# A change to a kernel

A Trainium2 kernel in Tile for eight cores. Each change is traced through the code before it is run; then its result is given, and at the end why.

## The inputs

From the reference program:

~~~python
kernel_name = 'mk_flamingo_gated_d1_seqx_r2_d42bd2'
~~~

The reference program's inputs, by name, type and shape, before any split over the cores:

~~~text
x: bfloat16 [8, 224, 512]
ctx_1024: bfloat16 [8, 750, 512]
g_xattn: bfloat16 [1]
g_ffn: bfloat16 [1]
L0_xattn_Wq: bfloat16 [512, 512]
L0_xattn_Wkv: bfloat16 [512, 1024]
L0_xattn_Wout: bfloat16 [512, 512]
L0_xattn_gm: bfloat16 [512]
L0_xattn_bm: bfloat16 [512]
L0_xattn_gl: bfloat16 [512]
L0_xattn_bl: bfloat16 [512]
L0_ffn_W_fc: bfloat16 [2048, 512]
L0_ffn_W_proj: bfloat16 [512, 2048]
~~~

## The kernel

This version passes the check below. Lines that stand in the diff are not repeated here, as marked.

~~~python
# ... lines 1 to 5 stand in the diff
ALU = mybir.AluOpType
ACTF = mybir.ActivationFunctionType
# ... lines 8 to 18 stand in the diff
    core = ("core_a", "core_b", "hbm")
# ... lines 20 to 27 stand in the diff
    def count(y):
        mem, n = f(0.0), 0
        for _ in range(5):
            reset = f(1.0) if mem - f(1.0) > 0 else f(0.0)
            mem = f(f(f(0.9) * mem) + y) - reset * f(1.0)
            n += int(mem - f(1.0) > 0)
        return n
    out = []
    for k in range(5):
        lo, hi = f(0.0), f(4.0)
        while True:
            mid = f((np.float64(lo) + np.float64(hi)) / 2)
            if mid == lo or mid == hi:
                break
            if count(mid) <= k:
                lo = mid
            else:
# ... lines 45 to 277 stand in the diff
~~~

## The check

Each version is built for the chip and then run in the instruction-level simulator with its race detector on. The run must end, and the outputs must be finite and agree with the reference within bounds. A version can fail by a data race, a semaphore race, a deadlock, NaN or inf, wrong values, a read of memory that it has not written, or a refusal by the build. The simulator fills memory that was never written with NaN and refuses most reads of bytes that still belong to an earlier tile. Tile gives a tile its slot at its first write; tiles of one tag take their slots in the order in which the code first writes them, while other ready work may be reordered; a deadlock over slots is found when the kernel is built.

## Change 1, to the kernel above

~~~diff
--- before.py
+++ after.py
@@ -1,5 +1,6 @@
 import numpy as np
 from concourse import mybir
+from concourse.libnrt import PhysicalAddress, get_dma_mask_from_physical, logical_to_physical_core_id
 F32 = mybir.dt.float32
 F16 = mybir.dt.float16
 BF16 = mybir.dt.bfloat16
@@ -8,11 +9,10 @@
 AX = mybir.AxisListType
 B, NQ, NC, D = 8, 224, 750, 512
 NK = NC + NQ
-NKP = 976
-KH = 487
-JT, JW = 8, 122
+JT = 8
+LASTK = NK - 7 * 128
 H, DH = 8, 64
-IT, IW = 2, 112
+QO, QW = (0, 128), (128, 96)
 FF = 2048
 EPS = 1e-5
 def input_shard_spec():
@@ -20,8 +20,6 @@
     return {
         "x": (core, None, None),
         "ctx_1024": (core, None, None),
-        "L0_ffn_W_fc": (core, None),
-        "L0_ffn_W_proj": (None, core),
     }
 def _spike_thresholds():
     f = np.float32
@@ -45,233 +43,412 @@
                 hi = mid
         out.append(float(lo))
     return out
+ORDER = """
+    warm st0 gm st1 r0 sx r1 cn0 st23 tc01 tc00 ec03 cn1 rx ec01 ec02:D tc11 ec00:D tc10 ec13:D ec12 v0
+    st45 r23 ec11 ec10 v1 lat r45 gl cn2 tl0 ev1 cn3 tl1 el1:D tc21 wf3 el0 cn4 tc20 cn5 el3 el2:D tc31
+    ec23 ec22:D tc30 ec21:D ec33 ec20:D ka1 ec31 ec32:D wf2 ec30:D kb1 kc1 q0 ek1:D wp2 q1 eq0:D s11
+    eq1:D wp1 ka0 mx110 kb0 kc0 mx111 ex110 wf0 ex111 s10 mx100 ek0 ka2 wp3 kb2 mx101 ex100 kc2 ex101 s00
+    wf1 mx000 ek2 ka3 kb3 mx001 ex000 kc3 tp10 ex001 s21 mx210 ek3 tp11 s01 mx211 ex210 wp0 mx010 ex211
+    v2 mx011 ex010 v3 tp21 ex011 s31 mx310 ev3 v4 tp01 mx311 ex310 v5 tp00 ex311 s20 ev5 mx200 v6 tp31
+    mx201 ex200 v7 evx s30 ev7:D ex201 mx300 tp20 pv21 mx301 pv01 ex300 pv31 ex301 pv11 no11 pv00 no01
+    tp30 pv10 pot1 eo1:D no00 wo1 pv20 x11 sf1 pv30 rf1 no10 pot0 xn1 eo0:D xt1 wo0 et1:D fc01 x10 fc11
+    sf0 re01 fc21 sq01 rf0 re11 sq11 fc31 re21 xn0 py00 sq21 re31 xt0 py01 sq31 et0 py02 py03 fc20 lg0
+    fc00 re20 sq20 py13 re00 fc10 lg1 py23 re10 sq00 fc30 lg2 pa0 re30 py33 sq30 sq10 pa1 lg3 pa2 pa3 pb0
+    lfa pb1 pb2 pb3 lfb
+"""
 def kernel(tc, ins, outs):
     nc = tc.nc
     x_d = ins["x"][0]
     ctx_d = ins["ctx_1024"][0]
     out_d = outs[0]
     thr = _spike_thresholds()
+    ET = mybir.EngineType
+    V, S, G, T = nc.vector, nc.scalar, nc.gpsimd, nc.tensor
     import contextlib
     with contextlib.ExitStack() as st:
         cp = st.enter_context(tc.sbuf_pool(name="const", bufs=1))
         wk = st.enter_context(tc.sbuf_pool(name="work", bufs=1))
-        ps = st.enter_context(tc.psum_pool(name="ps", bufs=2))
-        xin = cp.tile([IW, IT, D], BF16, name="xin")
-        for t in range(IT):
-            nc.sync.dma_start(out=xin[:, t, :], in_=x_d[t * IW:(t + 1) * IW, :])
+        ps = st.enter_context(tc.psum_pool(name="ps", bufs=1))
+        def psum(shape, dt, name):
+            return ps.tile(shape, dt, name=name, tag="U", bufs=4)
+        xin = cp.tile([128, 2, D], BF16, name="xin")
         cin = cp.tile([128, 6, D], BF16, name="cin")
-        for t in range(6):
-            r = min(128, NC - t * 128)
-            nc.sync.dma_start(out=cin[:r, t, :], in_=ctx_d[t * 128:t * 128 + r, :])
         gb = cp.tile([128, 4, 4], BF16, name="gb")
-        for i, k in enumerate(["gm", "bm", "gl", "bl"]):
+        gates = cp.tile([128, 2], BF16, name="gates")
+        wq = cp.tile([128, 4, D], BF16, name="wq")
+        wk_ = cp.tile([128, 4, D], BF16, name="wk_")
+        wv = cp.tile([128, 4, D], BF16, name="wv")
+        wout = cp.tile([128, 4, D], BF16, name="wout")
+        wfcT = cp.tile([128, 4, FF], BF16, name="wfcT")
+        wpjT = cp.tile([128, FF // 128, D], BF16, name="wpjT")
+        kv_r = ins["L0_xattn_Wkv"].rearrange("(c p) e -> p c e", p=128)
+        def load_vec(i, k):
             nc.scalar.dma_start(out=gb[:, i, :], in_=ins["L0_xattn_" + k].rearrange("(c p) -> p c", p=128))
-        gates = cp.tile([128, 2], BF16, name="gates")
-        nc.scalar.dma_start(out=gates[:, 0:1], in_=ins["g_xattn"].rearrange("(a b) -> a b", a=1).broadcast_to((128, 1)))
-        nc.scalar.dma_start(out=gates[:, 1:2], in_=ins["g_ffn"].rearrange("(a b) -> a b", a=1).broadcast_to((128, 1)))
-        wq = cp.tile([128, 4, D], BF16, name="wq")
-        nc.scalar.dma_start(out=wq[:], in_=ins["L0_xattn_Wq"].rearrange("(c p) e -> p c e", p=128))
-        wfc = cp.tile([128, 2, D], BF16, name="wfc")
-        nc.scalar.dma_start(out=wfc[:], in_=ins["L0_ffn_W_fc"].rearrange("(t p) d -> p t d", p=128))
-        wpj = cp.tile([128, 4, 256], BF16, name="wpj")
-        nc.scalar.dma_start(out=wpj[:], in_=ins["L0_ffn_W_proj"].rearrange("(c p) f -> p c f", p=128))
-        wkv = cp.tile([128, 4, 2 * D], BF16, name="wkv")
-        nc.scalar.dma_start(out=wkv[:], in_=ins["L0_xattn_Wkv"].rearrange("(c p) e -> p c e", p=128))
-        wout = cp.tile([128, 4, D], BF16, name="wout")
-        nc.scalar.dma_start(out=wout[:], in_=ins["L0_xattn_Wout"].rearrange("(c p) e -> p c e", p=128))
+        nc.sync.dma_start(out=cin[:, 0, :], in_=ctx_d[0:128, :])
+        load_vec(0, "gm")
+        nc.sync.dma_start(out=cin[:, 1, :], in_=ctx_d[128:256, :])
+        load_vec(1, "bm")
+        nc.sync.dma_start(out=xin[:, 0, :], in_=x_d[0:128, :])
+        nc.sync.dma_start(out=xin[:96, 1, :], in_=x_d[128:224, :])
+        nc.sync.dma_start(out=cin[:, 2:4, :], in_=ctx_d[256:512, :].rearrange("(t p) d -> p t d", p=128))
+        nc.sync.dma_start(out=wv[:], in_=kv_r[:, :, D:2 * D])
+        nc.sync.dma_start(out=cin[:, 4, :], in_=ctx_d[512:640, :])
+        nc.sync.dma_start(out=cin[:110, 5, :], in_=ctx_d[640:750, :])
+        nc.sync.dma_start(out=wk_[:], in_=kv_r[:, :, 0:D])
+        nc.sync.dma_start(out=wq[:], in_=ins["L0_xattn_Wq"].rearrange("(c p) e -> p c e", p=128))
+        nc.sync.dma_start(out=gates[:, 0:1], in_=ins["g_xattn"].rearrange("(a b) -> a b", a=1).broadcast_to((128, 1)))
+        nc.sync.dma_start(out=gates[:, 1:2], in_=ins["g_ffn"].rearrange("(a b) -> a b", a=1).broadcast_to((128, 1)))
+        nc.sync.dma_start(out=wout[:], in_=ins["L0_xattn_Wout"].rearrange("(c p) e -> p c e", p=128))
         ident = cp.tile([128, 128], F16, name="ident")
-        nc.gpsimd.memset(ident[:], 1.0)
-        nc.gpsimd.affine_select(out=ident[:], in_=ident[:], compare_op=ALU.is_equal, fill=0.0, base=0,
-                                pattern=[[-1, 128]], channel_multiplier=1)
-        identb = cp.tile([128, 128], BF16, name="identb")
-        nc.gpsimd.tensor_copy(identb[:], ident[:])
-        sel = cp.tile([8, 8, DH], F16, name="sel")
-        nc.gpsimd.memset(sel[:], 1.0)
-        nc.gpsimd.affine_select(out=sel[:], in_=sel[:], compare_op=ALU.is_equal, fill=0.0, base=0,
-                                pattern=[[-1, 8], [0, DH]], channel_multiplier=1)
-        mhalf = cp.tile([128, 8], F32, name="mhalf")
-        nc.gpsimd.memset(mhalf[:], -0.5)
-        gbf = cp.tile([128, 4, 4], F32, name="gbf")
-        nc.gpsimd.tensor_copy(gbf[:], gb[:])
+        G.memset(ident[:], 1.0)
+        G.affine_select(out=ident[:], in_=ident[:], compare_op=ALU.is_equal, fill=0.0, base=0,
+                        pattern=[[-1, 128]], channel_multiplier=1)
+        mhalf = cp.tile([128, 2], F32, name="mhalf")
+        G.memset(mhalf[:], -0.5)
+        mv = {}
+        for n, w in (("0", 1), ("1", 1), ("23", 2), ("45", 2)):
+            mv[n] = wk.tile([128, w, 2], F32, name="mv" + n)
+            G.memset(mv[n][:], 1.0)
+        xs = wk.tile([128, 2, 2], F32, name="xs")
+        G.memset(xs[:], float(D))
+        mvf = [wk.tile([128, 2], F32, name=f"mvf{it}") for it in range(2)]
+        G.memset(mvf[1][:], 1.0)
+        kT = cp.tile([128, 4, NK], F16, name="kT")
+        v = cp.tile([128, JT, H, DH + 1], F16, name="v")
+        G.memset(v[:, :, :, DH:DH + 1], 1.0)
+        pexp = [cp.tile([128, 2, 1024], F16, name=f"pexp{i}") for i in range(4)]
+        for t_ in pexp:
+            G.memset(t_[:, :, NK:1024], 0.0)
+        pT = [[cp.tile([128, 2 * JT * QW[it] + 128 - QW[it]], F16, name=f"pT{it}_{p_}") for p_ in range(4)]
+              for it in range(2)]
+        for p_ in range(4):
+            G.memset(pT[1][p_][:, 2 * 768:2 * 768 + 32], 0.0)
+        negm = [cp.tile([128, H], F32, name=f"negm{it}") for it in range(2)]
+        gbt = cp.tile([128, 4, 4], F32, name="gbt")
+        lat = wk.tile([128, 2, D], F16, name="lat")
+        junk = wk.tile([128, D], BF16, name="junk")
+        lnT = cp.tile([128, 4, NK], F16, name="lnT")
+        cn = wk.tile([128, 6, D], F16, name="cn")
+        qT = cp.tile([128, 4, NQ], F16, name="qT")
         tg = cp.tile([128, 2], F32, name="tg")
-        nc.scalar.activation(tg[:], gates[:], ACTF.Tanh)
         tg5 = cp.tile([128, 1], F32, name="tg5")
-        nc.gpsimd.tensor_scalar(tg5[:], tg[:, 1:2], 0.2, None, ALU.mult)
-        wmine = cp.tile([128, 2048], BF16, name="wmine")
-        pw = ps.tile([128, 4, 256], BF16, name="pw", tag="mm")
-        for c in range(4):
+        o16 = [cp.tile([128, H, DH], F16, name=f"o16_{it}") for it in range(2)]
+        oT = [wk.tile([128, 4, QW[it]], F16, name=f"oT{it}") for it in range(2)]
+        x1 = [cp.tile([128, D], F32, name=f"x1_{it}") for it in range(2)]
+        xn = [cp.tile([128, D], F16, name=f"xn{it}") for it in range(2)]
+        xnT = [cp.tile([128, 4, QW[it]], F16, name=f"xnT{it}") for it in range(2)]
+        hT = [cp.tile([128, 16, QW[it]], BF16, name=f"hT{it}") for it in range(2)]
+        xout = [cp.tile([128, D], BF16, name=f"xout{it}") for it in range(2)]
+        rs_ = {}
+        pt = {}
+        CT = {0: ("0", 0), 1: ("1", 0), 2: ("23", 0), 3: ("23", 1), 4: ("45", 0), 5: ("45", 1)}
+        GR = [[0], [1], [2, 3], [4, 5]]
+        def rows(k):
+            return min(128, NC - k * 128)
+        def copy(dve, dst, src):
+            if dve:
+                V.tensor_copy(dst, src)
+            else:
+                S.activation(dst, src, ACTF.Copy)
+        def affine(dve, dst, src, i, c):
+            if dve:
+                V.tensor_scalar(dst, src, gbt[:, i, c:c + 1], gbt[:, i + 1, c:c + 1], ALU.mult, ALU.add)
+            else:
+                S.activation(dst, src, ACTF.Identity, scale=gbt[:, i, c:c + 1], bias=gbt[:, i + 1, c:c + 1])
+        def warm(n):
+            p = psum([128, 512], F32, "pwarm")
+            for _ in range(n):
+                T.matmul(p[:, 0:128], lhsT=ident[:], rhs=ident[:], start=True, stop=True)
+        def stats(*jobs):
+            s6 = []
+            for m, src, r in jobs:
+                s6.append(wk.tile([128, 6], F32, name=f"s6_{len(names)}"))
+                names.append(0)
+                V.bn_stats(s6[-1][:r], src)
+            for (m, src, r), s_ in zip(jobs, s6):
+                V.bn_aggr(m, s_[:r])
+        names = []
+        def rstd(name, var, w):
+            r = wk.tile([128, w], F32, name="r" + name)
+            G.tensor_scalar(r[:], var, 1.0, EPS, ALU.mult, ALU.add)
+            G.tensor_tensor(r[:], r[:], mhalf[:, 0:w], ALU.pow)
+            rs_[name] = r
+        def st_(a, dve):
+            stats(*[(mv[a][:rows(k), CT[k][1], :], cin[:rows(k), k, :], rows(k)) for k in map(int, a)])
+        def sx(a, dve):
             for t in range(2):
-                nc.tensor.transpose(pw[:, c, t * 128:(t + 1) * 128], wfc[:, t, c * 128:(c + 1) * 128], identb[:])
-        nc.vector.tensor_copy(wmine[:, 0:1024], pw[:].rearrange("p a b -> p (a b)"))
-        pw2 = ps.tile([128, 2, 512], BF16, name="pw2", tag="mm")
-        for t in range(2):
+                w = QW[t]
+                S.activation(junk[:w], xin[:w, t, :], ACTF.Copy, accum_out=xs[:w, 0, t:t + 1])
+                S.activation(junk[:w], xin[:w, t, :], ACTF.Square, accum_out=xs[:w, 1, t:t + 1])
+        def rx(a, dve):
+            nm = wk.tile([128, 2], F32, name="nmx")
+            m2 = wk.tile([128, 2], F32, name="m2x")
+            r = wk.tile([128, 2], F32, name="rx")
+            G.tensor_scalar(nm[:], xs[:, 0, :], -1.0 / D, 0.0, ALU.mult, ALU.add)
+            G.tensor_scalar(r[:], xs[:, 1, :], (1.0 + EPS) / D, EPS * EPS, ALU.mult, ALU.add)
+            G.tensor_scalar(m2[:], nm[:], 1.0 + EPS, 0.0, ALU.mult, ALU.add)
+            G.tensor_tensor(m2[:], m2[:], nm[:], ALU.mult)
+            G.tensor_tensor(r[:], r[:], m2[:], ALU.subtract)
+            G.tensor_tensor(r[:], r[:], mhalf[:], ALU.pow)
+            rs_["x"], rs_["nmx"] = r, nm
+        def r_(a, dve):
+            if a[0] == "f":
+                rstd(a, mvf[int(a[1])][:, 1:2], 1)
+            else:
+                rstd(a, mv[a][:, :, 1], len(a))
+        def lat_(a, dve):
+            for t in range(2):
+                V.tensor_scalar(lat[:QW[t], t, :], xin[:QW[t], t, :], rs_["nmx"][:QW[t], t:t + 1], rs_["x"][:QW[t], t:t + 1],
+                                ALU.add, ALU.mult)
+        def cn_(a, dve):
+            k = int(a)
+            m, t = CT[k]
+            rr = rows(k)
+            V.tensor_scalar(cn[:rr, k, :], cin[:rr, k, :], mv[m][:rr, t, 0:1], rs_[m][:rr, t:t + 1], ALU.subtract, ALU.mult)
+        def gm(a, dve):
+            V.tensor_copy(gbt[:, 0:2, :], gb[:, 0:2, :])
+        def gl(a, dve):
+            V.tensor_copy(gbt[:, 2:4, :], gb[:, 2:4, :])
+        def tl(a, dve):
+            p = pt["tl" + a] = psum([128, 2, NQ], F16, "plt")
+            for cc in range(2):
+                c = 2 * int(a) + cc
+                for t in range(2):
+                    T.transpose(p[:, cc, QO[t]:QO[t] + QW[t]], lat[:QW[t], t, c * 128:(c + 1) * 128], ident[:QW[t], :QW[t]])
+        def el(a, dve):
+            c = int(a)
+            affine(dve, lnT[:, c, NC:NK], pt[f"tl{c // 2}"][:, c % 2, :], 2, c)
+        def tc_(a, dve):
+            g, c2 = int(a[0]), int(a[1])
+            p = pt["tc" + a] = psum([128, 2, 256], F16, "pct")
+            for cc in range(2):
+                c, n = 2 * c2 + cc, 0
+                for k in GR[g]:
+                    rr = rows(k)
+                    T.transpose(p[:, cc, n:n + rr], cn[:rr, k, c * 128:(c + 1) * 128], ident[:rr, :rr])
+                    n += rr
+        def ec(a, dve):
+            g, c = int(a[0]), int(a[1])
+            n, o = sum(rows(k) for k in GR[g]), GR[g][0] * 128
+            affine(dve, lnT[:, c, o:o + n], pt[f"tc{g}{c // 2}"][:, c % 2, :n], 0, c)
+        def q_(a, dve):
+            p = pt["q" + a] = psum([128, 2, 512], F32, "pq")
+            for mm_ in range(2):
+                m = int(a) * 2 + mm_
+                for c in range(4):
+                    T.matmul(p[:, mm_, 0:NQ], lhsT=wq[:, c, m * 128:(m + 1) * 128], rhs=lnT[:, c, NC:NK],
+                             start=(c == 0), stop=(c == 3))
+        def eq(a, dve):
+            m = 2 * int(a)
+            if dve:
+                V.tensor_scalar(qT[:, m:m + 2, :], pt["q" + a][:, :, 0:NQ], 8.0, None, ALU.mult)
+            else:
+                S.activation(qT[:, m:m + 2, :], pt["q" + a][:, :, 0:NQ], ACTF.Copy, scale=8.0)
+        def k_(part, m, dve):
+            if part == 0:
+                pt[f"k{m}"] = psum([128, 1024], F32, "pk")
+            a, b = ((0, 256), (256, 512), (512, NK))[part]
             for c in range(4):
-                nc.tensor.transpose(pw2[:, t, c * 128:(c + 1) * 128], wpj[:, c, t * 128:(t + 1) * 128], identb[:])
-        nc.vector.tensor_copy(wmine[:, 1024:2048], pw2[:].rearrange("p a b -> p (a b)"))
-        wall = cp.tile([128, 8, 2048], BF16, name="wall")
-        with tc.collective(replica_groups=[list(range(8))], shared_outs=[wall[:]], sems=1) as cc:
-            (recv,) = cc.sems
-            inc = cc.remote_dma_broadcast_einops(wall[:], wmine[:], remote_sem=recv, repeat="R p f -> S p R f")
-            cc.wait_inc(recv, inc, acquire=[wall[:]])
-        lnT = cp.tile([128, 4, NKP], F16, name="lnT")
-        nc.gpsimd.memset(lnT[:, :, NK:NKP], 0.0)
-        def stats(src, rows, name):
-            s6 = wk.tile([128, 6], F32, name="s6" + name)
-            nc.vector.bn_stats(s6[:rows], src)
-            mv = wk.tile([128, 2], F32, name="mv" + name)
-            nc.vector.bn_aggr(mv[:rows], s6[:rows])
-            return mv
-        def rstd(mv, rows, a, b, name):
-            r = wk.tile([128, 1], F32, name="r" + name)
-            nc.gpsimd.tensor_scalar(r[:rows], mv[:rows, 1:2], a, b, ALU.mult, ALU.add)
-            nc.gpsimd.tensor_tensor(r[:rows], r[:rows], mhalf[:rows, 0:1], ALU.pow)
-            return r
-        lat = wk.tile([128, IT, D], F16, name="lat")
-        for t in range(IT):
-            mv = stats(xin[:, t, :], IW, f"x{t}")
-            r = rstd(mv, IW, 1.0 + EPS, EPS * EPS, f"x{t}")
-            nc.vector.tensor_scalar(lat[:IW, t, :], xin[:, t, :], mv[:IW, 0:1], r[:IW], ALU.subtract, ALU.mult)
-        for c in range(4):
-            p = ps.tile([128, NQ], F16, name="plt", tag="mm")
-            for t in range(IT):
-                nc.tensor.transpose(p[:, t * IW:(t + 1) * IW], lat[:IW, t, c * 128:(c + 1) * 128], ident[:IW, :IW])
-            nc.vector.tensor_scalar(lnT[:, c, NC:NK], p[:], gbf[:, 2, c:c + 1], gbf[:, 3, c:c + 1], ALU.mult, ALU.add)
-        qT = cp.tile([128, 4, NQ], F16, name="qT")
-        for m2 in range(2):
-            p = ps.tile([128, 2, NQ], F32, name="pq", tag="mm")
-            for mm in range(2):
-                m = m2 * 2 + mm
+                T.matmul(pt[f"k{m}"][:, a:b], lhsT=wk_[:, c, m * 128:(m + 1) * 128], rhs=lnT[:, c, a:b],
+                         start=(c == 0), stop=(c == 3))
+        def ek(a, dve):
+            copy(dve, kT[:, int(a), :], pt["k" + a][:, 0:NK])
+        def v_(a, dve):
+            j = int(a)
+            if j % 2 == 0:
+                pt[f"v{j // 2}"] = psum([128, 2, 512], F32, "pv")
+            kw = 128 if j < 7 else LASTK
+            for c in range(4):
+                T.matmul(pt[f"v{j // 2}"][:kw, j % 2, :], lhsT=lnT[:, c, j * 128:j * 128 + kw], rhs=wv[:, c, :],
+                         start=(c == 0), stop=(c == 3))
+        def ev(a, dve):
+            p = pt["v3" if a == "x" else f"v{int(a) // 2}"]
+            if a in "x7":
+                j = 6 if a == "x" else 7
+                kw = 128 if j < 7 else LASTK
+                copy(dve, v[:kw, j, :, 0:DH], p[:kw, j - 6, :].rearrange("p (h d) -> p h d", h=H))
+            else:
+                j = int(a) - 1
+                copy(dve, v[:, j:j + 2, :, 0:DH], p[:].rearrange("p j (h d) -> p j h d", h=H))
+        unit = []
+        def s_(a, dve):
+            pr, it = int(a[0]), int(a[1])
+            w = QW[it]
+            pt["pe" + a] = pexp[len(unit) % 4]
+            unit.append(a)
+            s = [psum([128, 1024], F32, "s") for _ in range(2)]
+            for lo, hi in ((0, 512), (512, NK)):
+                for hh in range(2):
+                    hb = hh * DH
+                    T.matmul(s[hh][:w, lo:hi], lhsT=qT[hb:hb + DH, pr, QO[it]:QO[it] + w],
+                             rhs=kT[hb:hb + DH, pr, lo:hi], start=True, stop=True)
+            pt["s" + a] = s
+        def mx(a, dve):
+            pr, it, hh = map(int, a)
+            w, h = QW[it], 2 * pr + hh
+            V.tensor_reduce(negm[it][:w, h:h + 1], pt["s" + a[:2]][hh][:w, 0:NK], axis=AX.X, op=ALU.max, negate=True)
+        def ex(a, dve):
+            pr, it, hh = map(int, a)
+            w, h = QW[it], 2 * pr + hh
+            S.activation(pt["pe" + a[:2]][:w, hh, 0:NK], pt["s" + a[:2]][hh][:w, 0:NK], ACTF.Exp, bias=negm[it][:w, h:h + 1])
+        def tp(a, dve):
+            pr, it = int(a[0]), int(a[1])
+            w = QW[it]
+            nc.sync.dma_start_transpose(out=pT[it][pr][:, 0:2 * JT * w].rearrange("p (j q) -> p j q", j=2 * JT),
+                                        in_=pt["pe" + a][:w].rearrange("p a b -> p (a b)"))
+        def wf(a, dve):
+            i = int(a)
+            nc.sync.dma_start_transpose(out=wfcT[:, :, i * 512:(i + 1) * 512], in_=ins["L0_ffn_W_fc"][i * 512:(i + 1) * 512, :])
+        def wp(a, dve):
+            i = int(a)
+            nc.sync.dma_start_transpose(out=wpjT[:, 4 * i:4 * i + 4, :], in_=ins["L0_ffn_W_proj"][:, i * 512:(i + 1) * 512])
+        def pv(a, dve):
+            pr, it = int(a[0]), int(a[1])
+            w = QW[it]
+            if pr % 2 == 0:
+                pt[f"o{pr // 2}{it}"] = psum([128, 4, DH + 1], F32, "po")
+            po = pt[f"o{pr // 2}{it}"]
+            for hh in range(2):
+                for j in range(JT):
+                    kw = 128 if j < 7 else LASTK
+                    T.matmul(po[:, pr % 2 * 2 + hh, :], lhsT=pT[it][pr][:kw, (hh * JT + j) * w:(hh * JT + j) * w + 128],
+                             rhs=v[:kw, j, 2 * pr + hh, :], start=(j == 0), stop=(j == JT - 1))
+        def no(a, dve):
+            g, it = int(a[0]), int(a[1])
+            w, po = QW[it], pt["o" + a]
+            rs = wk.tile([128, 4], F32, name=f"rs{a}")
+            V.reciprocal(rs[:w], po[:w, :, DH])
+            V.tensor_tensor(o16[it][:w, 4 * g:4 * g + 4, :], po[:w, :, 0:DH],
+                            rs[:w].unsqueeze(2).broadcast_to((w, 4, DH)), ALU.mult)
+        def pot(a, dve):
+            it = int(a)
+            w = QW[it]
+            p = pt["pot" + a] = psum([128, 4, w], F16, "pot")
+            for c in range(4):
+                T.transpose(p[:, c, :], o16[it][:w, 2 * c:2 * c + 2, :].rearrange("p a b -> p (a b)"), ident[:w, :w])
+        def eo(a, dve):
+            copy(dve, oT[int(a)][:], pt["pot" + a][:])
+        def wo(a, dve):
+            it = int(a)
+            p = pt["wo" + a] = psum([128, D], F32, "pa")
+            for c in range(4):
+                T.matmul(p[:QW[it]], lhsT=oT[it][:, c, :], rhs=wout[:, c, :], start=(c == 0), stop=(c == 3))
+        def x1_(a, dve):
+            it = int(a)
+            w = QW[it]
+            V.scalar_tensor_tensor(x1[it][:w], pt["wo" + a][:w], tg[:w, 0:1], xin[:w, it, :], ALU.mult, ALU.add)
+        def sf(a, dve):
+            it = int(a)
+            stats((mvf[it][:QW[it]], x1[it][:QW[it]], QW[it]))
+        def xn_(a, dve):
+            it = int(a)
+            w = QW[it]
+            V.tensor_scalar(xn[it][:w], x1[it][:w], mvf[it][:w, 0:1], rs_["f" + a][:w], ALU.subtract, ALU.mult)
+        def xt(a, dve):
+            it = int(a)
+            w = QW[it]
+            p = pt["xt" + a] = psum([128, 4, w], F16, "pxt")
+            for c in range(4):
+                T.transpose(p[:, c, :], xn[it][:w, c * 128:(c + 1) * 128], ident[:w, :w])
+        def et(a, dve):
+            copy(dve, xnT[int(a)][:], pt["xt" + a][:])
+        def fc(a, dve):
+            q, it = int(a[0]), int(a[1])
+            p = pt["fc" + a] = psum([128, 4, 128], F32, "pf")
+            for k in range(4):
+                f = q * 4 + k
                 for c in range(4):
-                    nc.tensor.matmul(p[:, mm, :], lhsT=wq[:, c, m * 128:(m + 1) * 128], rhs=lnT[:, c, NC:NK],
-                                     start=(c == 0), stop=(c == 3))
-            nc.scalar.activation(qT[:, m2 * 2:m2 * 2 + 2, :], p[:], ACTF.Copy, scale=8.0)
-        cn = wk.tile([128, 6, D], F16, name="cn")
-        for t in range(6):
-            rr = min(128, NC - t * 128)
-            mv = stats(cin[:rr, t, :], rr, f"c{t}")
-            r = rstd(mv, rr, 1.0, EPS, f"c{t}")
-            nc.vector.tensor_scalar(cn[:rr, t, :], cin[:rr, t, :], mv[:rr, 0:1], r[:rr], ALU.subtract, ALU.mult)
-        for g in range(2):
-            for c in range(4):
-                p = ps.tile([128, 384], F16, name="pct", tag="mm")
-                n = 0
-                for t in range(3 * g, 3 * g + 3):
-                    rr = min(128, NC - t * 128)
-                    nc.tensor.transpose(p[:, n:n + rr], cn[:rr, t, c * 128:(c + 1) * 128], ident[:rr, :rr])
-                    n += rr
-                dst = lnT[:, c, g * 384:g * 384 + n]
-                if c % 2:
-                    nc.scalar.activation(dst, p[:, :n], ACTF.Identity, scale=gbf[:, 0, c:c + 1], bias=gbf[:, 1, c:c + 1])
+                    T.matmul(p[:, k, :QW[it]], lhsT=wfcT[:, c, f * 128:(f + 1) * 128], rhs=xnT[it][:, c, :],
+                             start=(c == 0), stop=(c == 3))
+        def re_(a, dve):
+            it = int(a[1])
+            rl = pt["rl" + a] = wk.tile([128, 4, QW[it]], F16, name="rl" + a)
+            S.activation(rl[:], pt["fc" + a][:, :, :QW[it]], ACTF.Relu)
+        def sq(a, dve):
+            q, it = int(a[0]), int(a[1])
+            V.tensor_tensor(hT[it][:, q * 4:q * 4 + 4, :], pt["rl" + a][:], pt["rl" + a][:], ALU.mult)
+        def proj(key, it, lo, hi, q):
+            if q == 0:
+                pt[key] = psum([128, hi - lo], F32, "py")
+            for f in range(4 * q, 4 * q + 4):
+                T.matmul(pt[key][:QW[it]], lhsT=hT[it][:, f, :], rhs=wpjT[:, f, lo:hi], start=(f == 0), stop=(f == 15))
+        def lif(key, it, lo, hi, parts):
+            w, py, n = QW[it], pt[key], (hi - lo) // parts
+            acc = wk.tile([128, hi - lo], F32, name=f"acc{it}{lo}")
+            sl = [slice(i * n, (i + 1) * n) for i in range(parts)]
+            for s in sl:
+                V.tensor_scalar(acc[:w, s], py[:w, s], thr[0], None, ALU.is_gt)
+            for k in range(1, 5):
+                for s in sl:
+                    V.scalar_tensor_tensor(acc[:w, s], py[:w, s], thr[k], acc[:w, s], ALU.is_gt, ALU.add)
+            for s in sl:
+                V.scalar_tensor_tensor(xout[it][:w, lo:hi][:, s], acc[:w, s], tg5[:w], x1[it][:w, lo:hi][:, s], ALU.mult, ALU.add)
+        def pab(half, a):
+            proj("p" + half, 0, 256 * (half == "b"), 256 + 256 * (half == "b"), int(a))
+        def lf(a, dve):
+            lif("p" + a, 0, 256 * (a == "b"), 256 + 256 * (a == "b"), 1)
+        def py_(a, dve):
+            i = int(a[0])
+            for q in ([int(a[1])] if i == 0 else range(4)):
+                proj(f"py{i}", 1, 128 * i, 128 * i + 128, q)
+        def lg(a, dve):
+            i = int(a)
+            lif(f"py{i}", 1, 128 * i, 128 * i + 128, 2)
+        def warm_(a, dve):
+            warm(36)
+            wtab = wk.tile([128, 1], F32, name="wtab")
+            S.activation(wtab[:], mhalf[:, 0:1], ACTF.Exp)
+        def gate():
+            S.activation(tg[:], gates[:], ACTF.Tanh)
+            G.tensor_scalar(tg5[:], tg[:, 1:2], 0.2, None, ALU.mult)
+        STAGES = dict(warm=warm_, sx=sx, rx=rx, lat=lat_, gm=gm, gl=gl, st=st_, r=r_, cn=cn_, tl=tl, el=el, tc=tc_, ec=ec,
+                      q=q_, eq=eq, ka=lambda a, d: k_(0, int(a), d), kb=lambda a, d: k_(1, int(a), d),
+                      kc=lambda a, d: k_(2, int(a), d), ek=ek, v=v_, ev=ev, s=s_, mx=mx, ex=ex, tp=tp, wf=wf, wp=wp, pv=pv,
+                      no=no, pot=pot, eo=eo, wo=wo, x=x1_, sf=sf, rf=lambda a, d: r_("f" + a, d), xn=xn_, xt=xt, et=et, fc=fc,
+                      re=re_, sq=sq, pa=lambda a, d: pab("a", a), pb=lambda a, d: pab("b", a), lf=lf, py=py_, lg=lg)
+        with tc.manual_schedule(engines={ET.PE, ET.DVE, ET.Activation, ET.Pool, ET.SP}):
+            for op in ORDER.split():
+                op, _, eng = op.partition(":")
+                if op in STAGES:
+                    STAGES[op]("", eng == "D")
+                elif op == "evx":
+                    ev("x", eng == "D")
+                elif op in ("lfa", "lfb"):
+                    lf(op[2], False)
+                elif op[:2] == "x1":
+                    x1_(op[2:], False)
                 else:
-                    nc.vector.tensor_scalar(dst, p[:, :n], gbf[:, 0, c:c + 1], gbf[:, 1, c:c + 1], ALU.mult, ALU.add)
-        kT = cp.tile([128, 4, NKP], F16, name="kT")
-        v = cp.tile([128, JT, D], F16, name="v")
-        def kproj(m):
-            p = ps.tile([128, 2, 512], F32, name="pk", tag="S")
-            for c in range(4):
-                for h in range(2):
-                    nc.tensor.matmul(p[:, h, 0:488], lhsT=wkv[:, c, m * 128:(m + 1) * 128],
-                                     rhs=lnT[:, c, h * 488:(h + 1) * 488], start=(c == 0), stop=(c == 3))
-            nc.scalar.activation(kT[:, m, :].rearrange("p (a b) -> p a b", a=2), p[:, :, 0:488], ACTF.Copy)
-        def vproj(j):
-            p = ps.tile([128, D], F32, name="pv", tag="mm")
-            for c in range(4):
-                nc.tensor.matmul(p[:JW, :], lhsT=lnT[:, c, j * JW:(j + 1) * JW], rhs=wkv[:, c, D:2 * D],
-                                 start=(c == 0), stop=(c == 3))
-            if j % 2:
-                nc.vector.tensor_copy(v[:JW, j, :], p[:JW, :])
-            else:
-                nc.scalar.activation(v[:JW, j, :], p[:JW, :], ACTF.Copy)
-        for m in range(4):
-            kproj(m)
-        for j in range(JT):
-            vproj(j)
-        pexp = [wk.tile([128, NKP], F16, name=f"pexp{i}") for i in range(4)]
-        for t_ in pexp:
-            nc.gpsimd.memset(t_[:, NK:NKP], 0.0)
-        xT_out = cp.tile([IW, IT, D], BF16, name="xout")
-        for it in range(IT):
-            negm = wk.tile([128, H], F32, name=f"negm{it}")
-            ssum = wk.tile([128, H], F32, name=f"ssum{it}")
-            po = ps.tile([128, 4, IW], F32, name="po", tag="po", bufs=1)
-            pts = []
-            for h in range(H):
-                pr, hb = h // 2, (h % 2) * DH
-                s = ps.tile([128, 2, 512], F32, name="s", tag="S")
-                for hf in range(2):
-                    nc.tensor.matmul(s[:IW, hf, 0:KH], lhsT=qT[hb:hb + DH, pr, it * IW:(it + 1) * IW],
-                                     rhs=kT[hb:hb + DH, pr, hf * KH:(hf + 1) * KH], start=True, stop=True)
-                nc.vector.tensor_reduce(negm[:IW, h:h + 1], s[:IW, :, 0:KH], axis=AX.XY, op=ALU.max, negate=True)
-                pe = pexp[h % 4]
-                nc.scalar.activation(pe[:IW, 0:NK].rearrange("p (a b) -> p a b", a=2), s[:IW, :, 0:KH], ACTF.Exp,
-                                     bias=negm[:IW, h:h + 1], accum_out=ssum[:IW, h:h + 1])
-                pt = ps.tile([128, JT, IW], F16, name="pt", tag="mm")
-                for j in range(JT):
-                    nc.tensor.transpose(pt[:JW, j, :], pe[:IW, j * JW:(j + 1) * JW], ident[:IW, :IW])
-                pts_ = wk.tile([128, JT, IW], F16, name="pts", tag="pts", bufs=3)
-                nc.vector.tensor_copy(pts_[:JW], pt[:JW])
-                pts.append(pts_)
-                if h % 2:
-                    for j in range(JT):
-                        for hh in range(2):
-                            hd = h - 1 + hh
-                            nc.tensor.matmul(po[hh * DH:(hh + 1) * DH, pr, :], lhsT=v[:JW, j, hd * DH:(hd + 1) * DH],
-                                             rhs=pts[hd][:JW, j, :], start=(j == 0), stop=(j == JT - 1))
-            rs = wk.tile([128, H], F32, name=f"rs{it}")
-            nc.vector.reciprocal(rs[:IW], ssum[:IW])
-            rs16 = wk.tile([128, H], F16, name=f"rs16{it}")
-            nc.vector.tensor_copy(rs16[:IW], rs[:IW])
-            prt = ps.tile([8, IW], F16, name="prt", tag="mm")
-            nc.tensor.transpose(prt[:, :], rs16[:IW, :], ident[:IW, :IW])
-            rsT = wk.tile([8, IW], F16, name=f"rsT{it}")
-            nc.vector.tensor_copy(rsT[:], prt[:])
-            pb = ps.tile([128, 4, IW], F32, name="pb", tag="mm")
-            for pr in range(4):
-                nc.tensor.matmul(pb[:, pr, :], lhsT=sel[:, 2 * pr:2 * pr + 2, :].rearrange("p a b -> p (a b)"),
-                                 rhs=rsT[:], start=True, stop=True)
-            bc = wk.tile([128, 4, IW], F32, name=f"bc{it}")
-            nc.scalar.activation(bc[:], pb[:], ACTF.Copy)
-            oT = wk.tile([128, 4, IW], F16, name=f"oT{it}")
-            nc.vector.tensor_tensor(oT[:], po[:], bc[:], ALU.mult)
-            pa = ps.tile([128, D], F32, name="pa", tag="mm")
-            for c in range(4):
-                nc.tensor.matmul(pa[:IW], lhsT=oT[:, c, :], rhs=wout[:, c, :], start=(c == 0), stop=(c == 3))
-            x1 = wk.tile([128, D], F32, name=f"x1{it}")
-            nc.vector.scalar_tensor_tensor(x1[:IW], pa[:IW], tg[:IW, 0:1], xin[:, it, :], ALU.mult, ALU.add)
-            mv = stats(x1[:IW], IW, f"f{it}")
-            r = rstd(mv, IW, 1.0, EPS, f"f{it}")
-            xn = wk.tile([128, D], F16, name=f"xn{it}")
-            nc.vector.tensor_scalar(xn[:IW], x1[:IW], mv[:IW, 0:1], r[:IW], ALU.subtract, ALU.mult)
-            pxt = ps.tile([128, 4, IW], F16, name="pxt", tag="mm")
-            for c in range(4):
-                nc.tensor.transpose(pxt[:, c, :], xn[:IW, c * 128:(c + 1) * 128], ident[:IW, :IW])
-            xnT = wk.tile([128, 4, IW], F16, name=f"xnT{it}")
-            nc.vector.tensor_copy(xnT[:], pxt[:])
-            hT = wk.tile([128, 16, IW], BF16, name=f"hT{it}")
-            for q4 in range(4):
-                pf = ps.tile([128, 4, IW], F32, name="pf", tag="mm")
-                for k in range(4):
-                    f = q4 * 4 + k
-                    rk, t = f // 2, f % 2
-                    for c in range(4):
-                        nc.tensor.matmul(pf[:, k, :], lhsT=wall[:, rk, c * 256 + t * 128:c * 256 + (t + 1) * 128],
-                                         rhs=xnT[:, c, :], start=(c == 0), stop=(c == 3))
-                rl = wk.tile([128, 4, IW], F16, name="rl", tag="rl", bufs=2)
-                nc.scalar.activation(rl[:], pf[:], ACTF.Relu)
-                nc.vector.tensor_tensor(hT[:, q4 * 4:q4 * 4 + 4, :], rl[:], rl[:], ALU.mult)
-            py = ps.tile([128, D], F32, name="py", tag="mm")
-            for f in range(16):
-                rk, t = f // 2, f % 2
-                nc.tensor.matmul(py[:IW], lhsT=hT[:, f, :], rhs=wall[:, rk, 1024 + t * 512:1024 + (t + 1) * 512],
-                                 start=(f == 0), stop=(f == 15))
-            acc = wk.tile([128, D], F32, name=f"acc{it}")
-            nc.vector.tensor_scalar(acc[:IW], py[:IW], thr[0], None, ALU.is_gt)
-            for k in range(1, 5):
-                nc.vector.scalar_tensor_tensor(acc[:IW], py[:IW], thr[k], acc[:IW], ALU.is_gt, ALU.add)
-            nc.vector.scalar_tensor_tensor(xT_out[:, it, :], acc[:IW], tg5[:IW], x1[:IW], ALU.mult, ALU.add)
-            oall = cp.tile([IW, 8, D], BF16, name=f"oall{it}")
-            with tc.collective(replica_groups=[list(range(8))], shared_outs=[oall[:]], sems=1) as cc:
-                (recv,) = cc.sems
-                inc = cc.remote_dma_broadcast_einops(oall[:], xT_out[:, it, :], remote_sem=recv, repeat="R p f -> S p R f")
-                cc.wait_inc(recv, inc, acquire=[oall[:]])
-            nc.sync.dma_start(out=out_d[:, it * IW:(it + 1) * IW, :].rearrange("r p f -> p r f"), in_=oall[:])
+                    name = op.rstrip("0123456789")
+                    STAGES[name](op[len(name):], eng == "D")
+                if op == "ek1":
+                    gate()
+                if op in ("tc00", "tc11"):
+                    warm(4)
+        chunks = [(0, 0, 512), (1, 0, 256), (1, 256, 512)]
+        land = [cp.tile([128, 7, b - a], BF16, name=f"land{i}") for i, (_, a, b) in enumerate(chunks)]
+        def route(arm):
+            rank = arm.logical % 8
+            root = logical_to_physical_core_id(arm.logical - rank, arm.node_id_4 & 1, trn_type="TRN2")
+            phys = [logical_to_physical_core_id(arm.logical - rank + r, arm.node_id_4 & 1, trn_type="TRN2")
+                    for r in range(8)]
+            masks = [get_dma_mask_from_physical(p_, root) for p_ in phys]
+            return rank, PhysicalAddress.from_phys(root, node_id=arm.node_id_4), masks
+        def outputs():
+            for it, a, b in chunks:
+                nc.scalar.dma_start(out=out_d[0, QO[it]:QO[it] + QW[it], a:b], in_=xout[it][:QW[it], a:b])
+            with tc.collective(replica_groups=[list(range(8))], shared_outs=[t_[:] for t_ in land], sems=3) as cc:
+                for arm in tc.SwitchCoreId([ET.Pool, ET.SP]):
+                    rank, root, masks = route(arm)
+                    if not rank:
+                        cc.wait_entry_barrier(synchronizes=[t_[:] for t_ in land])
+                    for i, (it, a, b) in enumerate(chunks):
+                        w, o = QW[it], QO[it]
+                        if rank:
+                            cc.remote_dma(land[i][:w, rank - 1, :], xout[it][:w, a:b], remote_sem=cc.sems[i],
+                                          pid=root.pnc, routing_id=root.rid, dma_engine_mask=masks[rank])
+                        else:
+                            cc.wait_inc(cc.sems[i], sum(bin(m).count("1") for m in masks[1:]),
+                                        acquire=[land[i][:w]])
+                            nc.sync.dma_start(out=out_d[1:8, o:o + w, a:b].rearrange("r p f -> p r f"),
+                                              in_=land[i][:w])
+        outputs()
~~~

### Trace

1. The hunks in order.
 - Import: adds the routing helpers.
 - Constants: `QO, QW = (0, 128), (128, 96)` and `LASTK = NK - 7 * 128` = 974-896 = 78.
 - Shard spec: both FFN weights leave the sharded set, and the weight gather goes.
 - `ORDER`: one list of stages under `manual_schedule`.
 - Buffers: PSUM has one tag "U" with 4 slots. New SBUF tiles include `pT`, `wfcT`, `wpjT`, `land`, `xs` and the `mv` set.
 - Stages: DMA transposes replace the PE transposes of exp and of the weights; a ones column in `v` gives the softmax sum.
 - Output: seven cores send three chunks to rank 0 on three semaphores.

2. PSUM space. The largest "U" tile is `[128, 1024]` F32, 4 KiB or two banks; four slots are 16 KiB, the whole PSUM. Every matmul range stays in one bank: keys split at 256, 512 and 974, scores at 512, and `po` is 4*65*4 = 1040 bytes. The space fits exactly.

3. Does a fifth live "U" tile appear, which could deadlock?
 - First trips: `tc01`, `tc00` and a warm tile make 3. `ec03`, `ec02` free `tc01` before `tc11`, and `ec00` closes `tc00` before `tc10`.
 - Around `tl0 tl1 tc21` there are 3; `tc20` comes after `el0`, again 3.
 - `ka1` joins `tc31`, `tc30`: 3.
 - `s11` takes two beside `q1`: 3.
 - At `s01`, `ek3` has closed `k3`, so s21 and s01 hold 4.
 - At `s30`, `ex200` has freed one s20 tile; the other, `v3` and two s30 tiles make 4.
 - At `pv01`, s30's two and two `po` tiles make 4; `pv31` and `pv11` reuse those `po` tiles.
 - Last: `pa` with `py3`, then `pb` with `pa`, are 2.
 The count never exceeds 4, and each releasing reader precedes the next claimant in `ORDER`.

4. Does any stage precede its producer?
 - `v0` follows ec00 to ec03, `kb1` follows all of group 2, `kc1` follows `ec30` and `el2`. `q0` follows all four `el`.
 - Queries for pairs 2 and 3 come from `eq1`, before `s21`.
 - `py00` needs `sq01`; `py03` needs `sq31`, listed just ahead. `pa0` follows `sq00`, `pa1` follows `sq10`, `pa3` follows `sq30`.
 - `x11` is caught by `op[:2] == "x1"`, and `evx` by its own branch.
 No producer is late.

5. Does `pexp` reuse overwrite unread data? Units run s11, s10, s00, s21, s01, s31, s20, s30 over slots 0,1,2,3,0,1,2,3. `ex010` follows `tp11`, `ex310` follows `tp10`, `ex200` follows `tp00`, `ex300` follows `tp21`. These are tracked tile accesses, so the write waits for the transpose's completion.

6. Are the padded reads written? `pexp` columns 974 to 1023 are zeroed. For 96 queries the last `lhsT` slice starts at 15*96 = 1440 and ends at 1568; the transpose fills to 1536 and `G.memset(pT[1][p_][:, 2 * 768:2 * 768 + 32], 0.0)` fills the rest. For j=7 only 78 rows enter on both operands. `v` columns 64 are set to 1.0 for all rows. Output rows 96 to 127 of `po` are finite and unused.

7. Do accumulation groups clear each other? The Trainium skill's PSUM page says a first matmul clears bits over the whole bank in the quadrants written. In `pk`, part 0 ends all four matmuls before part 1 starts. In `po`, each head's eight matmuls finish before the next head starts. The long `pa` group stays open while `py3` runs, but another slot means other banks. The cleared bits belong only to finished groups.

8. Transposes. All are on `nc.sync`, one stream, 2-byte types, rows 128, 96 or 512, all multiples of 16, with SBUF destinations. The Trainium skill's DMA page forbids only two transposing streams in flight together; there is one. `wfcT` gets (p, c, f) and `wpjT[:, 4*i + c]` gets f chunks, matching `fc` and `proj`.

9. Does `rx` make a bad value in rows 96 to 127, column 1? `xs` holds 512 for sum and for square sum there. `nm` = -1; `r` = fp32(1.00001 + 1e-10), the same word as fp32(1.00001); `m2` is that word too. `r - m2` is 0, and 0 to the power -0.5 is inf in those 32 lanes. Readers: `lat_` uses `[:QW[t], t:t + 1]`, so column 1 only to row 95. Column 0 is fully written by real data. The inf reaches no output. Whether the check also objects to an unread lane is not decided by the printed lines, which require finite outputs; this stays a live risk. The `mv` and `mvf` fills of 1.0 give variance 1, finite.

10. SBUF total: weights about 48 KiB, `pexp` 16, `pT` 28.3, `cin` and `cn` 12, `kT` and `lnT` 15.2, `v` 8.1, `land` 14, `hT` 7, `rl` 7, the rest near 28: about 184 KiB of roughly 208. It fits.

11. The output exchange. Ranks 1 to 7 write separate planes `land[i][:w, rank - 1, :]`. Each chunk has its own semaphore, and rank 0 waits for the popcounts of `masks[1:]`, all seven senders' engines, so no partial count passes. Chunk 0 uses 128 rows, the others 96, and the read uses `[:w]`. `land` has `bufs=1` with no earlier user, so early arrival hits no earlier access. Rank 0 writes plane 0 and planes 1 to 7 disjointly. Other ranks write only plane 0 of their own output; how outputs of other ranks are judged is not printed.

12. Legality: Pool ops touch SBUF only; each DVE op has at most one PSUM tensor input; all compute starts at partition 0 or 64. These hold.

13. Weighing. Slots, order, padding and accumulation close. The riskiest new access is the remote write into `land`, closed by the counted wait with `acquire=[land[i][:w]]`. The remaining doubt is the inf in unread lanes of `rx`, then the rank 0-only output. The forecast is that the version passes, with E the main alternative.

Verdict before the run: it passes the check (chance of passing: 62 in 100).

### Result

The version read memory that it had not written, or went out of bounds.

~~~text
concourse.bass_interp.WorkerFailure: Worker process crashed during simulation: 1 (exit code 1), 2 (exit code 1), 3 (exit code 1), 4 (exit code 1), 5 (exit code 1), 6 (exit code 1), 7 (exit code 1), 8 (exit code 1)
Worker 1 raised RuntimeError: Attempt to read data for sbuf tensor gb_105 (id: 8) accessed memory that's uninitialized
(The other workers' errors are in this exception's `raised`, and on stderr.)
~~~

## Trying a fix

The message names the SBUF tensor `gb_105`, the tile `gb`, read while part of it was never written; its worker list shows all eight workers crashed. `gb` has four slots on its middle axis. The old loop over `["gm", "bm", "gl", "bl"]` filled all four. The change replaced it by `load_vec(0, "gm")` and `load_vec(1, "bm")` only. Stage `gm` copies slots 0 and 1, which are loaded. Stage `gl` runs `V.tensor_copy(gbt[:, 2:4, :], gb[:, 2:4, :])`, and slots 2 and 3 have no writer. Step 4 traced `el` to `q0` but not `gl` to its load. The latent affine in `el` needs the real scale and shift, so a fill would give wrong values; the repair must load both vectors. `gates`, all weights, `cin` and `xin` do have loads.

~~~diff
--- before.py
+++ after.py
@@ -91,4 +91,6 @@
         nc.sync.dma_start(out=xin[:, 0, :], in_=x_d[0:128, :])
         nc.sync.dma_start(out=xin[:96, 1, :], in_=x_d[128:224, :])
+        load_vec(2, "gl")
+        load_vec(3, "bl")
         nc.sync.dma_start(out=cin[:, 2:4, :], in_=ctx_d[256:512, :].rearrange("(t p) d -> p t d", p=128))
         nc.sync.dma_start(out=wv[:], in_=kv_r[:, :, D:2 * D])
~~~

Slots 2 and 3 of `gb` gain a tracked write before `gl`, with the same source view that the passing kernel used, so the read finds data and `el` gets the right scale and shift. No tile, slot or semaphore of the exchange is added. The crash may have hidden a later fault: the inf lanes of `rx`, the padded reads, or the remote writes into `land`. None of these has a proven defect, so passing is likely. Chance of passing: 86 in 100.

The patched version passed the check.

The run confirms that the two loads were all that the version lacked to pass the check; the patched version was not run on a chip. The patch cures the fault: the real `gl` and `bl` vectors arrive before the copy that reads them. It gives up no part of the change and adds two small DMAs on `nc.scalar`. Directly after `load_vec(1, "bm")` would serve as well. The inf lanes of `rx`, the padded reads and the writes into `land` did not fail the check.

## Why change 1 failed

The stated check decides the case: this read of memory that the version has not written fails. Tile orders the `gl` copy behind writes to the same bytes, but it can order nothing where no write exists. Before the change, one loop filled all four rows ahead of the copy into `gbf`.

A chip would be harmed as well: leftover SBUF bytes in rows 2 and 3 of `gbt` would scale and shift the latent columns of `lnT`, and from there reach queries, keys and values.

The trace in hindsight. No step visited the loads of `gb`. Step 1 passed over the input DMAs, and step 4 asked "Does any stage precede its producer?" but did not include `gl`. It accepted all four `el` without following `gbt[:, i, c:c + 1]` with `i` = 2 back to `gb`, so its closing line "No producer is late." missed a read with no producer at all. Counting the calls of `load_vec`, two against four rows read, would have shown it before the run.

Step 6 checked padded reads only. Step 9's inf in unread lanes was named in step 13 as the first remaining doubt; the patched version leaves `rx` as it is, so that inf did not fail the check.

Step 8 was wrong to say that the DMA page "forbids only" two transposing streams in flight together. The same page of the Trainium skill also says to keep a DMA transpose apart from remote writes that arrive on or leave the core, and the trace never weighed that for the sends into `land`. It is not the fault reported here.

To carry over. When a load loop is replaced by single calls to a helper, list every slice of the destination tile that is read and match each to a call that writes it, including calls meant to come later in a schedule.
